# A change to a kernel

A Trainium2 kernel in raw Bass. Each change is traced through the code before it is run; then its result is given, and at the end why.

## The inputs

From the reference program:

~~~python
kernel_name = 'mk_prb_d2_jaxref_r8_631ba5'
~~~

The reference program's inputs, by name, type and shape:

~~~text
L0_attn_x: float32 [2, 1024, 128]
L0_attn_Wq: float32 [128, 128]
L0_attn_bq: float32 [128]
L0_attn_Wk: float32 [128, 128]
L0_attn_bk: float32 [128]
L0_attn_Wv: float32 [128, 128]
L0_attn_bv: float32 [128]
L0_attn_Wo: float32 [128, 128]
L0_attn_bo: float32 [128]
L0_ffn_Wr: float32 [8, 128]
L0_ffn_W1: float32 [8, 128, 512]
L0_ffn_b1: float32 [8, 512]
L0_ffn_W2: float32 [8, 512, 128]
L0_ffn_b2: float32 [8, 128]
L1_attn_Wq: float32 [1024, 128]
L1_attn_Wk: float32 [256, 128]
L1_attn_Wv: float32 [256, 128]
L1_attn_Wo: float32 [128, 1024]
L1_ffn_W_in: float32 [2040, 128]
L1_ffn_b_in: float32 [2040]
L1_ffn_W_out: float32 [128, 2040]
~~~

## The kernel

This version passes the check below. Parts that the changes do not touch are left out, as marked.

~~~python
import math
from contextlib import ExitStack
import numpy as np
import concourse.bass as bass
from concourse import mybir
ALU = mybir.AluOpType
ACT = mybir.ActivationFunctionType
AX = mybir.AxisListType
F32 = mybir.dt.float32
BF16 = mybir.dt.bfloat16
P = 128
B, S, D = 2, 1024, 128
NT = B * S // P
TB = S // P
CH = 512
# ... lines 16 to 19 left out
SHIFT0 = 64
NSH = 3
# ... lines 22 to 34 left out
class Chain:
    def __init__(self, eng, sem, start=0):
        self.eng, self.sem, self.start, self.n = eng, sem, start, 0
    def __call__(self, ins):
        ins.then_inc(self.sem, 1)
        self.n += 1
        self.eng.wait_ge(self.sem, self.start + self.n)
def is_at(n, value):
    return isinstance(n, int) and n == value
def wait(eng, sem, value):
    if not (isinstance(value, int) and value <= 0):
        eng.wait_ge(sem, value)
class Room:
    def __init__(self, nc, ctx, stage):
        self.nc, self.ctx, self.stage = nc, ctx, stage
    def sb(self, name, shape, dt=F32):
        return self.ctx.enter_context(self.nc.sbuf_tensor(f"{self.stage}_{name}", shape, dt))
    def ps(self, name, shape, dt=F32):
        return self.ctx.enter_context(self.nc.psum_tensor(f"{self.stage}_{name}", shape, dt))
    def sem(self, name):
        return self.ctx.enter_context(self.nc.semaphore(f"{self.stage}_{name}"))
# ... lines 56 to 73 left out
def project_layer0(nc, g):
    with ExitStack() as ctx:
# ... lines 76 to 101 left out
        v_ready, v_kept, r_ready = r.sem("v_ready"), r.sem("v_kept"), r.sem("r_ready")
# ... lines 103 to 105 left out
        with nc.Block() as block:
            @block.sync
            def _(sp):
                sp.dma_start(g.x[:, :, :], g.d_x.rearrange("b (j p) d -> p (b j) d", p=P)).then_inc(x_in, 16)
                for dst, src in ((g.ident, g.d_ident), (g.identb, g.d_identb), (wq, g.d_wq0), (wk, g.d_wk0),
                                 (wv, g.d_wv0), (wr, g.d_wr), (bq, g.d_bq0), (bk, g.d_bk0), (bv, g.d_bv0),
                                 (g.maskq, g.d_maskq), (g.maskk, g.d_maskk), (g.desc, g.d_desc)):
# ... lines 113 to 119 left out
                for w, order in enumerate(((0, 1, 0, 1, 2, 0), (0, 0, 1, 1, 0, 2))):
                    for b in range(B):
                        for s, part in enumerate(order):
                            sp.dma_start(g.d_stack0[w, b, :, s * DH0:(s + 1) * DH0, :],
                                         parts[:, w, part, b * S:(b + 1) * S]).then_inc(saved, 16)
                sp.wait_ge(saved, 16 * 2 * B * 6)
            @block.vector
            def _(dve):
# ... lines 128 to 145 left out
                for t in range(NT):
                    dve.wait_ge(v_ready, t + 1)
# ... lines 148 to 152 left out
            def _(act):
                act.wait_ge(var_ready, 1)
                act.activation(rs[:, 1, :], rs[:, 0, :], ACT.Sqrt).then_inc(root_ready, 1)
                for c in range(NCQ):
                    act.wait_ge(turned, c + 1)
                    act.activation(g.xnT[:, c * CH:(c + 1) * CH], ps_t[:, c % 2, :], ACT.Copy).then_inc(xnT_ready, 1)
                act.wait_ge(w_in, 16 * 12)
                for u in range(2 * NCQ):
# ... lines 161 to 171 left out
                    act.activation(parts[:, w, 1, cols], rest[:, u % 2, :], ACT.Copy).then_inc(mid_ready, 1)
            @block.tensor
            def _(pe):
                pe.wait_ge(w_in, 16 * 12)
                for t in range(NT):
# ... lines 177 to 179 left out
                    last = pe.transpose(ps_t[:, (t // 4) % 2, (t % 4) * P:(t % 4 + 1) * P], xn[:, t, :], g.ident[:, :])
# ... lines 181 to 190 left out
                for t in range(NT):
# ... lines 192 to 195 left out
                    pe.matmul(ps_v[:, t % 2, 0:P], g.ones[0:1, :], bv[0:1, :], start=False, stop=True).then_inc(v_ready, 1)
# ... lines 197 to 199 left out
def attend_layer0(nc, g):
    with ExitStack() as ctx:
        r = Room(nc, ctx, "a0")
        NQ = 4
        GR = 4
        GW = P // GR
        q = r.sb("q", [P, NQ, S], BF16)
        k = r.sb("k", [P, NQ, S], BF16)
        v = r.sb("v", [P, 2, TB, GW])
        nil = r.sb("nil", [P, CH], BF16)
        none = r.sb("none", [P, S], BF16)
        top = r.sb("top", [P, TB, 2])
        peak = r.sb("peak", [P, TB])
        left = r.sb("left", [P, TB])
        shift = r.sb("shift", [P, 2, TB, NSH], BF16)
        PW = sum(S - j * P for j in range(TB))
        PO = [sum(S - a * P for a in range(j)) for j in range(TB)]
        prob = r.sb("prob", [P, 2, PW])
        oT = r.sb("oT", [P, S])
        osum = r.sb("osum", [P, TB, VW0])
        rec = r.sb("rec", [P, TB])
        ps_row = r.ps("ps_row", [P, 2, CH])
        ps_col = r.ps("ps_col", [P, 2, S])
        ps_out = r.ps("ps_out", [P, S])
        qk_in = [r.sem(f"qk_in{i}") for i in range(NQ)]
        blank, v_ready = r.sem("blank"), r.sem("v_ready")
        row_ready, row_read = r.sem("row_ready"), r.sem("row_read")
        shift_ready, step = r.sem("shift_ready"), r.sem("step")
# ... lines 228 to 255 stand in the diff
                def load(n, h):
                    stacks = g.d_stack0.rearrange("w b h r n -> w (b h) r n")
                    sp.dma_start(q[0:ROWS0, h, :], stacks[0, bass.ds(n, 1)]).then_inc(qk_in[h], 16)
                    sp.dma_start(k[0:ROWS0, h, :], stacks[1, bass.ds(n, 1)]).then_inc(qk_in[h], 16)
                sp.wait_ge(blank, 2)
                for h in range(NQ):
# ... lines 262 to 293 stand in the diff
                    i, c = UNITS[u]
                    width = min(CH, (i + 1) * P - c * CH)
                    diag = (i + 1) * P <= (c + 1) * CH
                    if u == 0:
                        pe.wait_ge(qk_in[h], i4 * 32 + 32)
                        wait(pe, cleared, i4 * NQ + (h - NQ + 1))
                    wait(pe, row_read, unit - 1)
                    last = pe.matmul(ps_row[:, u % 2, 0:width], q[:, h, i * P:(i + 1) * P],
                                     k[:, h, c * CH:c * CH + width], start=True, stop=True)
                    if diag:
# ... lines 304 to 409 stand in the diff
                    chain(dve.tensor_copy(shift[:, p, :, 1], left[:, :]))
                    dve.tensor_tensor(shift[:, p, :, 2], left[:, :], shift[:, p, :, 1],
                                      ALU.subtract).then_inc(shift_ready, 1)
                def keep(n, base):
                    wait(dve, kept, n)
                    for x in range(2):
                        dve.wait_ge(row_ready, base + (x + 1))
                        grouped = ps_row[:, x, :].rearrange("p (i a w) -> p i w a", a=GR, w=GW)[:, :, 0:VW0, :]
                        dve.tensor_reduce(osum[:, 4 * x:4 * x + 4, :], grouped, AX.X, ALU.add).then_inc(row_read, 1)
                    dve.wait_ge(row_read, base + 2)
                    chain = Chain(dve, rec_ready, n)
                    chain(dve.reciprocal(rec[:, :], osum[:, :, DH0]))
                    b = n // H0
                    o = g.o0[:, bass.ds(b, 1), :, bass.ds((n % H0) * DH0, DH0)]
                    dve.tensor_tensor(o, osum[:, :, 0:DH0],
# ... lines 425 to 435 stand in the diff
                set_up(dve.memset(k[:, :, :], 0.0))
                set_up(dve.memset(k[SHIFT0:SHIFT0 + NSH, :, :], 1.0))
# ... lines 438 to 445 stand in the diff
        w1, w2, b1, w_in = g.w1, g.w2, g.b1, g.experts_in
        hid = r.sb("hid", [P, 2, HC, CH])
        pr = r.sb("pr", [P, NT, NE])
        ta = r.sb("ta", [P, NT, NE])
        tb = r.sb("tb", [P, NT, NE])
        pick = r.sb("pick", [P, NT, NE])
        m1 = r.sb("m1", [P, NT])
        ps_h = r.ps("ps_h", [P, 4, CH])
        ps_y = r.ps("ps_y", [P, 2, 4, P])
        chained = r.sem("chained")
        exp_in, exp_out = r.sem("exp_in"), r.sem("exp_out")
        h_ready, h_read, y_ready, y_read = r.sem("h_ready"), r.sem("h_read"), r.sem("y_ready"), r.sem("y_read")
        NCK = NT * P // CH
        TC = CH // P
        with nc.Block() as block:
            @block.sync
            def _(sp):
                sp.dma_start(g.win[:, :], g.d_win).then_inc(g.trees_in, 16)
                sp.dma_start(g.bin32[:, :], g.d_bin).then_inc(g.trees_in, 16)
                sp.dma_start(g.wout[:, 0:NCH - 1, :], g.d_wout[0:(NCH - 1) * P, :].rearrange(
                    "(c p) d -> p c d", p=P)).then_inc(g.trees_in, 16)
                sp.dma_start(g.wout[0:LASTW, NCH - 1, :], g.d_wout[(NCH - 1) * P:WIDTH, :]).then_inc(g.trees_in, 16)
            @block.tensor
            def _(pe):
                pe.wait_ge(w_in, 48)
                def second(c, e, first):
                    s = c * NE + e
                    pe.wait_ge(h_read, s * HC + HC)
                    if not (first and e < 2):
# ... lines 475 to 480 left out
                def chunk(c, first):
                    for e in range(NE):
                        for hc in range(HC):
                            if not (first and e == 0):
# ... lines 485 to 487 left out
                        if e >= 1:
                            second(c, e - 1, first)
                    second(c, NE - 1, first)
                chunk(0, True)
                with pe.Fori(1, NCK) as c:
                    chunk(c, False)
            @block.scalar
            def _(act):
# ... lines 496 to 498 left out
                def chunk(c, first):
                    for e in range(NE):
                        for hc in range(HC):
                            s = (c * NE + e) * HC + hc
                            act.wait_ge(h_ready, s + 1)
                            if hc == 0 and not (first and e < 2):
# ... lines 505 to 508 left out
                with act.Fori(1, NCK) as c:
                    chunk(c, False)
            @block.vector
            def _(dve):
# ... lines 513 to 515 left out
                def first_of(dst, src):
                    chain(dve.tensor_reduce(m1[:, :], src[:, :, :], AX.X, ALU.max))
                    chain(dve.tensor_tensor(tb[:, :, :], src[:, :, :], wide(m1), ALU.is_ge))
                    chain(dve.tensor_tensor(tb[:, :, :], tb[:, :, :], g.desc[:, :].rearrange(
                        "p (t e) -> p t e", e=NE), ALU.mult))
                    chain(dve.tensor_reduce(m1[:, :], tb[:, :, :], AX.X, ALU.max))
                    chain(dve.tensor_tensor(dst[:, :, :], tb[:, :, :], wide(m1), ALU.is_ge))
                chain(dve.tensor_reduce(m1[:, :], g.logits[:, :, :], AX.X, ALU.max))
                dve.tensor_tensor(ta[:, :, :], g.logits[:, :, :], wide(m1), ALU.subtract).then_inc(exp_in, 1)
                dve.wait_ge(exp_out, 1)
                chain(dve.tensor_reduce(m1[:, :], pr[:, :, :], AX.X, ALU.add))
# ... lines 527 to 548 left out
                with dve.Fori(0, NCK) as c:
                    chunk(c)
def project_layer1(nc, g):
    with ExitStack() as ctx:
# ... lines 553 to 559 left out
        cos = r.sb("cos", [P, S])
        sin = r.sb("sin", [P, S])
        own = r.sb("own", [P, H1 // 2, H1], BF16)
        quantile = r.sb("quantile", [P, 2, TB])
        oT = r.sb("oT", [P, 2, P])
# ... lines 565 to 580 left out
        first = r.sb("first", [P, B, H1 // 2, TB, H1], BF16)
        prod = r.sb("prod", [P, 2, CH], BF16)
        rows = r.sb("rows", [H1, 2, 2 * B, CH])
# ... lines 584 to 596 left out
        v_ready, v_kept = r.sem("v_ready"), r.sem("v_kept")
# ... lines 598 to 602 left out
        stat_ready, mu_ready, spot_ready, sd_ready, done = (r.sem("stat_ready"), r.sem("mu_ready"), r.sem("spot_ready"),
                                                            r.sem("sd_ready"), r.sem("done"))
# ... lines 605 to 608 left out
        MQ = H1 // 2
        KUNITS = [(b, m, half) for b in range(B) for m in range(MK) for half in range(2)]
        QUNITS = [(b, m, half) for b in range(B) for half in range(2) for m in range(MQ)]
        NK, NQU = len(KUNITS), len(QUNITS)
        UNITS = [(b, MQ + m, half) for b, m, half in KUNITS] + QUNITS
        NU = len(UNITS)
# ... lines 615 to 617 left out
        with nc.Block() as block:
            @block.sync
            def _(sp):
# ... lines 621 to 628 left out
                for v, (b, m, half) in enumerate(UNITS):
# ... lines 630 to 636 left out
                for p in range(NBUF):
                    sp.wait_ge(saved[p], 16 * NU // NBUF)
            @block.tensor
            def _(pe):
                pe.wait_ge(w_in, 16 * 10)
                def turn(t):
# ... lines 643 to 645 left out
                    pe.transpose(ps_a[0:NE, t % 2, P:2 * P], g.comb[:, t, :], g.ident[:, :]).then_inc(turned, 1)
# ... lines 647 to 664 left out
                for t in range(NT):
# ... lines 666 to 668 left out
                    pe.matmul(ps_b[:, t % 2, 0:KV1 * DH1], g.xnT[:, t * P:(t + 1) * P], wv[:, :],
                              start=True, stop=True).then_inc(v_ready, 1)
# ... lines 671 to 703 left out
                def gather(u):
# ... lines 705 to 708 left out
                    pe.matmul(ps_b[0:H1, 0, :], own[:, m, :], prod[:, u % 2, :], start=(m == 0), stop=(m == MQ - 1),
                              skip_group_check=True)
# ... lines 711 to 739 left out
                pe.wait_ge(rot_a, NU)
# ... lines 741 to 750 left out
            def _(dve):
# ... lines 752 to 763 left out
                for t in range(NT):
                    b, j = t // TB, t % TB
                    dve.wait_ge(v_ready, t + 1)
# ... lines 767 to 800 left out
                spread, base, trial, floor = (g.search[:, :, kind, :] for kind in range(4))
# ... lines 802 to 810 left out
            def _(pool):
# ... lines 812 to 825 left out
                def place_means(b, n):
                    means = kmean[:, b, n, :].rearrange("p (m i h) -> p m i h", m=1, h=1).broadcast_to([P, 2, TB, H1])
                    mine = own[:, 2 * n:2 * n + 2, :].rearrange("p m (i h) -> p m i h", i=1).broadcast_to([P, 2, TB, H1])
                    pool.tensor_tensor(first[:, b, 2 * n:2 * n + 2, :, :], means, mine, ALU.mult).then_inc(first_ready, 1)
# ... lines 830 to 839 left out
            def _(act):
                for t in range(NT):
# ... lines 842 to 844 left out
                    act.activation(oT[:, t % 2, :], ps_a[:, t % 2, 0:P], ACT.Copy).then_inc(oT_ready, 1)
                    act.activation(cT[:, t % 2, :], ps_a[0:NE, t % 2, P:2 * P], ACT.Copy).then_inc(oT_ready, 1)
                act.wait_ge(var_ready, 1)
                act.activation(rs[:, 1, :], rs[:, 0, :], ACT.Sqrt).then_inc(root_ready, 1)
                for c in range(NCQ):
                    act.wait_ge(xturned, c + 1)
                    act.activation(g.xnT[:, c * CH:(c + 1) * CH], ps_a[:, c % 2, :], ACT.Copy).then_inc(xnT_ready, 1)
                def keep_keys(v):
# ... lines 853 to 855 left out
                    for x in range(2):
                        dst = keys[:, b, 2 * m:2 * m + 2, half * 4:half * 4 + 4, x * DH1:(x + 1) * DH1]
                        act.activation(dst.rearrange("p n t d -> p t n d"), src, ACT.Copy).then_inc(k_kept, 1)
                def keep_gram(s):
# ... lines 860 to 867 left out
                    act.activation(kmean[:, b, :, t], src[:, :, DH1], ACT.Copy, scale=part).then_inc(gram_kept, 1)
                def shorten(u):
# ... lines 870 to 872 left out
                    act.activation(short[:, u % NQB, :], full[:, (NK + u) % NBUF, :], ACT.Copy).then_inc(short_ready, 1)
                def keep_rows(group):
                    act.wait_ge(rows_ready, (group + 1) * MQ)
                    for kind in range(2):
                        act.activation(rows[:, kind, group, :], ps_b[0:H1, kind, :], ACT.Copy).then_inc(rows_kept, 1)
# ... lines 878 to 891 left out
                act.activation(mu[:, :], ps_q[:, 0, NM:2 * NM], ACT.Copy).then_inc(mu_ready, 1)
                act.wait_ge(spot_ready, 1)
                act.activation(sd[:, :], var[:, :], ACT.Sqrt).then_inc(sd_ready, 1)
def attend_layer1(nc, g):
    with ExitStack() as ctx:
        r = Room(nc, ctx, "a1")
        NH = B * H1
# ... lines 899 to 901 left out
        COUNTS = 3
        NB = 16
        NSC = 4
# ... lines 905 to 909 left out
        PW = sum((i + 1) * P for i in range(TB))
# ... lines 911 to 929 left out
        oT = r.sb("oT", [P, S])
# ... lines 931 to 980 left out
        t_ready, t_read, pv_done = r.sem("t_ready"), r.sem("t_read"), r.sem("pv_done")
        oT_ready, proj_ready, x_kept, out_done = r.sem("oT_ready"), r.sem("proj_ready"), r.sem("x_kept"), r.sem("out_done")
        think = r.sem("think")
        def parts_of(n):
            if not isinstance(n, int):
                return True, True, True, True, True
            return n + 1 < NH, 0 <= n < NH, 1 <= n <= NH, 2 <= n <= NH + 1, 3 <= n <= NH + 2
        def sections(eng, section):
            for n in range(-1, NSC):
                section(n, n // NSC, n % NSC)
            with eng.Fori(1, NH // NSC - 1) as i:
                for h in range(NSC):
                    section(i * NSC + h, i, h)
            for n in range(NH - NSC, NH + 3):
                section(n, n // NSC, n % NSC)
# ... lines 996 to 999 left out
        pull, base, trials = search[:, :, 0, :], search[:, :, 1, :], search[:, :, 2:2 + COUNTS, :]
        with nc.Block() as block:
            @block.sync
            def _(sp):
# ... lines 1004 to 1023 left out
                with sp.Fori(1, NH // 2 - 1) as i:
                    for p in range(2):
                        sp.wait_ge(s_ready, (i * 2 + p + 1) * TB)
                        load(i * 2 + 2 + p, p)
                        sp.wait_ge(pv_done, (i * 2 + p - 1) * TU)
                        load_v(i * 2 + p, p)
                for p in range(2):
                    sp.wait_ge(pv_done, (NH - 3 + p) * TU)
# ... lines 1032 to 1038 left out
            def _(pe):
                def scores(n, i2, p, j):
# ... lines 1041 to 1043 left out
                    wait(pe, s_kept, n * TB + (j - 1))
                    width = (i + 1) * P
# ... lines 1046 to 1052 left out
                def turn(n, h, u, x):
# ... lines 1054 to 1057 left out
                    wait(pe, t_read, n * TU + (x - 1))
# ... lines 1059 to 1068 left out
                def weigh(n, n2, p, u, x):
                    if x == 0:
                        wait(pe, x_kept, n * TB)
                        pe.wait_ge(v_in[p], n2 * 16 + 16)
                    pe.wait_ge(t_read, n * TU + (x + 1))
                    a = 0
                    for c, lo, hi in CHUNKS[x]:
                        b = a + hi - lo
                        m = pe.matmul(ps_o[0:VW1, lo // HALF, (lo % HALF) * P:CH], v[:, p, c, :],
                                      kT[:, u % 2, a * P:b * P], start=(c == 0), stop=(c == LAST[lo // HALF]))
                        a = b
                    m.then_inc(pv_done, 1)
# ... lines 1081 to 1089 left out
                def section(n, i4, h):
                    ahead, _, sorting, gating, leaving = parts_of(n)
                    late = not isinstance(n, int) or n + 2 < NH
                    p1 = (h + 1) % 2
                    i2 = i4 * 2 + (h + 1) // 2
                    if is_at(n, -1):
                        scores(0, 0, 0, 0)
                        scores(0, 0, 0, 1)
                    if ahead:
                        scores(n + 1, i2, p1, 2)
                    if leaving:
                        for t in range(6):
                            project(n - 3, t)
                    if ahead:
                        scores(n + 1, i2, p1, 3)
                    if leaving:
                        project(n - 3, 6)
                        project(n - 3, 7)
                    odd = h % 2
                    if gating:
                        turn(n - 2, h + 2, odd, 0)
                        turn(n - 2, h + 2, odd + 1, 1)
                    for x in range(TU):
                        if sorting and x == TU - 1:
                            pe.wait_ge(verdict_ready, n)
                            pe.matmul(ps_t[0:1, 1 - odd, 0:TB], g.ones[:, 0:1], verdict[:, :], start=True,
                                      stop=True).then_inc(flag_back, 1)
                        if gating:
                            weigh(n - 2, i4 * 2 + h // 2 - 1, h % 2, odd + x, x)
                            if x + 2 < TU:
                                turn(n - 2, h + 2, odd + x, x + 2)
                        if ahead and x in (0, 1, 3, 5):
                            scores(n + 1, i2, p1, HALF + (x + 1) // 2)
                        if late and x in (6, 7):
                            scores(n + 2, i4 * 2 + (h + 2) // 2, 1 - p1, x - 6)
# ... lines 1125 to 1128 left out
            def _(pool):
# ... lines 1130 to 1132 left out
                def section(n, i4, h):
                    ahead, counting, sorting, _, _ = parts_of(n)
# ... lines 1135 to 1140 left out
                    def after(number):
# ... lines 1142 to 1168 left out
                    def first_move():
# ... lines 1170 to 1174 left out
                        pool.tensor_tensor(trials[:, p, 1, :], fac[:, :], base[:, p, :], ALU.add).then_inc(moved, 1)
                        pool.wait_ge(moved, n * (COUNTS - 1) + 1)
                        did(pool.tensor_tensor(gap[:, :], trials[:, p, 0, :], trials[:, p, 1, :], ALU.subtract))
                    def second_move():
# ... lines 1179 to 1182 left out
                        number = did(pool.tensor_tensor(cross[:, :], gap[:, :], dc[:, :], ALU.mult))
# ... lines 1184 to 1188 left out
                        number = did(pool.tensor_tensor(den[:, :], square[:, :], reach[:, 1, :], ALU.mult))
                        did(pool.tensor_tensor(cross[:, :], cross[:, :], pull[:, p, :], ALU.add))
                        after(number)
                        number = did(pool.tensor_tensor(fac[:, :], den[:, :], inverse[:, :], ALU.pow))
# ... lines 1193 to 1196 left out
                    def pick():
                        wait(pool, cutoff_ready, n - 1)
# ... lines 1199 to 1206 left out
                    pool.sem_clear(think)
# ... lines 1208 to 1228 left out
            def _(act):
                def count(n, h, c, s):
# ... lines 1231 to 1239 left out
                    wait(act, tallied, n * NTAL + (u - 1))
# ... lines 1241 to 1243 left out
                def gate(n, h, j):
                    i = GATES[j]
                    if j == 0:
                        act.wait_ge(cutoff_ready, n + 1)
                        wait(act, t_ready, n * TU)
                    act.activation(short[:, OFF[i]:OFF[i] + (i + 1) * P], columns(h, i), ACT.Relu, scale=-STEEP,
                                   bias=cutoff[:, h % 2, i:i + 1]).then_inc(gated, 1)
                def weights(n, u, x):
                    act.wait_ge(t_ready, n * TU + (x + 1))
                    wait(act, pv_done, n * TU + (x - 1))
                    act.activation(kT[:, u % 2, :], ps_t[:, u % 2, :], ACT.Exp).then_inc(t_read, 1)
                def copy_out(n):
                    act.wait_ge(pv_done, n * TU + TU)
                    wait(act, proj_ready, n * TB)
                    for x in range(2):
                        act.activation(oT[0:VW1, x * CH:(x + 1) * CH], ps_o[0:VW1, x, :], ACT.Copy).then_inc(oT_ready, 1)
                def section(n, i4, h):
                    _, counting, _, gating, leaving = parts_of(n)
                    odd = h % 2
                    for s in range(TB):
                        if counting:
                            count(n, h, 0, s)
                        if leaving and s == 2:
                            copy_out(n - 3)
                    if gating:
                        for j in range(TB):
                            gate(n - 2, h + 2, j)
                    for s in range(TB):
                        if counting:
                            count(n, h, 1, s)
                        if gating and s % 2:
                            weights(n - 2, odd + s // 2, s // 2)
                    if gating:
                        weights(n - 2, odd + HALF, HALF)
                    for s in range(TB):
                        if counting:
                            count(n, h, 2, s)
                        if gating and s % 2:
                            weights(n - 2, odd + HALF + 1 + s // 2, HALF + 1 + s // 2)
# ... lines 1283 to 1285 left out
            def _(dve):
                def section(n, i4, h):
                    ahead, counting, sorting, gating, leaving = parts_of(n)
# ... lines 1289 to 1296 left out
                    def after(number):
                        dve.wait_ge(step, number)
                    def here():
                        dve.sem_inc(step, 1)
                        made[0] += 1
                        after(made[0])
                    dve.sem_clear(step)
# ... lines 1304 to 1308 left out
                    def sort(i, stage):
                        buf = lows(i)
# ... lines 1311 to 1321 left out
                    def keep_scores(j):
                        i = TILE[j]
                        if j == 0:
                            wait(dve, t_ready, (n - 2) * TU)
                        wait(dve, s_kept, (n + 1) * TB + j)
                        dve.wait_ge(s_ready, (n + 1) * TB + (j + 1))
                        shift = g.search.rearrange("p n k i -> p n (k i)")[:, bass.ds(n + 1, 1), 3 * TB + i:3 * TB + i + 1]
# ... lines 1329 to 1334 left out
                    def do_again(i):
                        w = (i + 1) * P
                        dve.sem_clear(redo)
# ... lines 1338 to 1344 left out
                        top = peak[:, hg % NSC, i:i + 1]
                        chain(dve.tensor_tensor(thr[:, i:i + 1], again[:, ROUNDS - 1, 7:8], top, ALU.subtract))
                        chain(dve.tensor_scalar(columns(hg, i), columns(hg, i), top, None, ALU.subtract))
                    def judge(number):
                        after(number)
                        any_bad = dve.value_load(flag[0:1, TB:TB + 1], min_val=0, max_val=4 * TB * P)
                        with dve.If(any_bad > 0):
                            dve.sem_clear(redo)
# ... lines 1353 to 1374 left out
                    if is_at(n, -1):
# ... lines 1376 to 1378 left out
                        dve.sem_inc(blank, 3)
# ... lines 1380 to 1383 left out
                    if sorting:
                        dve.wait_ge(sifted, n)
                        dve.tensor_reduce(found[:, :], far.rearrange("p c s -> p s c"), AX.X, ALU.min).then_inc(found_ready, 1)
                        dve.tensor_reduce(found2[:, :], low2.rearrange("p c s -> p s c"), AX.X, ALU.max).then_inc(found_ready, 1)
# ... lines 1388 to 1456 left out
                dve.wait_ge(x_kept, NH * TB)
def walk_trees(nc, g):
    with ExitStack() as ctx:
# ... lines 1460 to 1480 left out
        with nc.Block() as block:
            @block.sync
            def _(sp):
# ... lines 1484 to 1488 left out
            def _(pool):
# ... lines 1490 to 1499 left out
            def _(pe):
# ... lines 1501 to 1544 left out
            def _(act):
# ... lines 1546 to 1551 left out
                def turned(t, p, first):
                    for x in range(NCK):
                        act.wait_ge(t_ready, t * NCK + (x + 1))
                        full = 4 * P if x < NCK - 1 else (NCH - 1 - 4 * x) * P
                        if x < NCK - 1:
                            act.activation(mT[:, x % 2, 0:full], ps_t[:, x % 2, 0:full], ACT.Copy).then_inc(t_read, 1)
# ... lines 1558 to 1571 left out
            def _(dve):
# ... lines 1573 to 1579 left out
                def walk(t, p):
# ... lines 1581 to 1586 left out
                    for d in range(DEPTH):
                        lo, nx = 2 ** d - 1, 2 ** (d + 1) - 1
                        here = path[:, :, lo:lo + 2 ** d]
# ... lines 1590 to 1621 left out
        g.ident = r.sb("ident", [P, P])
        g.identb = r.sb("identb", [P, P], BF16)
        g.maskq = r.sb("maskq", [P, P], BF16)
        g.maskk = r.sb("maskk", [P, P], BF16)
# ... lines 1626 to 1682 left out
    for _ in range(60):
# ... lines 1684 to 1724 left out
~~~

## The check

Each version is built for the chip and then run in the instruction-level simulator with its race detector on. The run must end, and the outputs must be finite and agree with the reference within bounds. A version can fail by a data race, a semaphore race, a deadlock, NaN or inf, wrong values, a read of memory that it has not written, or a refusal by the build. The simulator fills memory that was never written with NaN and refuses most reads of bytes that still belong to an earlier tile.

## Change 1, to the kernel above

~~~diff
--- before.py
+++ after.py
@@ -228,28 +228,38 @@
         col_ready, col_read = r.sem("col_ready"), r.sem("col_read")
         pv_done, out_read = r.sem("pv_done"), r.sem("out_read")
         rec_ready, kept = r.sem("rec_ready"), r.sem("kept")
-        cleared = r.sem("cleared")
+        cleared, hidden, calm = r.sem("cleared"), r.sem("hidden"), r.sem("calm")
         NH = B * H0
         SCALE = float(1.0 / (8.0 ** 0.5))
         UNITS = [(i, c) for i in range(TB) for c in range((i * P) // CH + 1)]
         NU = len(UNITS)
+        EARLY = 4
         CU = TB + 1
+        TURN = 6
         STEPS = 4
-        assert NU % 2 == 0 and CU % 2 == 1 and NH % NQ == 0
+        assert NU == 12 and CU % 2 == 1 and NH % NQ == 0
         def row_base(n):
-            if is_at(n, 0):
-                return NU
-            if is_at(n, NH):
-                return row_base(NH - 1) + 2
-            return n * (NU + 2) + (NU - 2)
-        def heads(eng, section):
-            for n in range(NQ):
-                section(n, 0, n)
+            if not isinstance(n, int) or 2 <= n <= NH - 2:
+                return n * (NU + 2) + NU
+            if n < 2:
+                return EARLY + (n + 1) * NU
+            return (NH - 2) * (NU + 2) + NU + {NH - 1: 10, NH: 12, NH + 1: 14}[n]
+        def col_unit(n, j):
+            return n * CU + 1 + j + (1 if j >= TURN and not is_at(n, NH - 1) else 0)
+        def shift_unit(n):
+            return n * CU - CU + 1 + TURN if not is_at(n, 0) else 0
+        def sections(eng, section):
+            for n in range(-1, NQ):
+                section(n, n // NQ, n % NQ)
             with eng.Fori(1, NH // NQ - 1) as i:
                 for h in range(NQ):
                     section(i * NQ + h, i, h)
-            for n in range(NH - NQ, NH + 1):
+            for n in range(NH - NQ, NH + 2):
                 section(n, n // NQ, n % NQ)
+        def parts_of(n):
+            if not isinstance(n, int):
+                return True, True, True, True, True
+            return 0 <= n < NH, 1 <= n <= NH, 2 <= n <= NH + 1, n + 1 < NH, n + 2 < NH
         with nc.Block() as block:
             @block.sync
             def _(sp):
@@ -262,32 +272,48 @@
                     load(h, h)
                 with sp.Fori(1, NH // NQ) as i:
                     for h in range(NQ):
-                        sp.wait_ge(col_ready, i * (NQ * CU) + (h - NQ + 1) * CU)
+                        sp.wait_ge(col_ready, i * (NQ * CU) + (h - NQ + 1) * CU + 1)
                         load(i * NQ + h, h)
             @block.gpsimd
             def _(pool):
-                def values(n, p, first=False):
-                    if not first:
-                        pool.wait_ge(pv_done, n - 1)
+                zero = pool.to_reg(0.0)
+                def values(n, p):
+                    wait(pool, pv_done, n - 1)
                     src = g.v0.rearrange("p n j w -> p n (j w)")[:, bass.ds(n, 1), :]
                     pool.tensor_copy(v[:, p, :, 0:VW0], src.rearrange("p o (j w) -> p (o j) w", w=VW0)).then_inc(v_ready, 1)
+                    pool.wait_ge(v_ready, n + 1)
+                    pool.sem_inc(calm, 1)
                 def clear(n, h):
-                    pool.wait_ge(v_ready, n + 2)
-                    pool.wait_ge(col_ready, n * CU + CU)
+                    pool.wait_ge(col_ready, n * CU + CU + 1)
                     pool.tensor_tensor(q[SHIFT0:SHIFT0 + NSH, h, :], none[SHIFT0:SHIFT0 + NSH, :],
                                        none[SHIFT0:SHIFT0 + NSH, :], ALU.add).then_inc(cleared, 1)
                     pool.wait_ge(cleared, n + 1)
+                    pool.sem_inc(calm, 1)
+                def hide(n, p, j, done):
+                    pool.wait_ge(col_read, col_unit(n, j) + 1)
+                    pool.sem_inc(calm, 1)
+                    pool.wait_ge(calm, done)
+                    diagonal = prob[:, p, PO[j]:PO[j] + P]
+                    pool.affine_select(diagonal, diagonal, [[1, P]], ALU.is_ge, zero, base=0,
+                                       channel_multiplier=-1).then_inc(hidden, 1)
+                def section(n, i4, h):
+                    here, after, _, _, _ = parts_of(n)
+                    done = 0
+                    pool.sem_clear(calm)
+                    if not (is_at(n, -1) or is_at(n, 0)) and (not isinstance(n, int) or n - 1 < NH - NQ):
+                        clear(n - 1, (h - 1) % NQ)
+                        done += 1
+                    if here:
+                        values(n, h % 2)
+                        done += 1
+                        for j in range(TB):
+                            done += 1
+                            hide(n, h % 2, j, done)
+                        pool.wait_ge(hidden, n * TB + TB)
+                        pool.sem_inc(calm, 1)
+                        pool.wait_ge(calm, done + 1)
                 pool.wait_ge(blank, 4)
-                values(0, 0, True)
-                values(1, 1, True)
-                clear(0, 0)
-                values(2, 0)
-                clear(1, 1)
-                values(3, 1)
-                with pool.Fori(1, NH // NQ) as i:
-                    for h in range(NQ):
-                        clear(i * NQ + (h - 2), (h + 2) % NQ)
-                        values(i * NQ + h, h % 2)
+                sections(pool, section)
             @block.tensor
             def _(pe):
                 def row_unit(n, i4, h, unit, u):
@@ -304,106 +330,136 @@
                         last = pe.matmul(ps_row[:, u % 2, width - P:width], g.identb[:, :], g.maskq[:, :],
                                          start=False, stop=True, skip_group_check=True)
                     last.then_inc(row_ready, 1)
+                def column(n, p, h, j):
+                    unit = col_unit(n, j)
+                    if is_at(n, 0) and j == 0:
+                        pe.wait_ge(col_read, 1)
+                    else:
+                        wait(pe, col_read, unit - 1)
+                    buf = ((p + 1) % 2 + (unit - n * CU - 1)) % 2
+                    n_q = S - j * P
+                    for c in range(0, n_q, CH):
+                        w = min(CH, n_q - c)
+                        m = pe.matmul(ps_col[:, buf, c:c + w], k[:, h, j * P:(j + 1) * P],
+                                      q[:, h, j * P + c:j * P + c + w], start=True, stop=True)
+                    m.then_inc(col_ready, 1)
+                def turn_shift(n, p):
+                    wait(pe, col_read, shift_unit(n) - 1)
+                    pe.wait_ge(shift_ready, n + 1)
+                    for i in range(TB):
+                        m = pe.matmul(ps_col[0:NSH, p, i * P:(i + 1) * P], shift[:, p, i, :], g.identb[:, :],
+                                      start=True, stop=True)
+                    m.then_inc(col_ready, 1)
                 def pv(n, p, x):
                     bank = 0 if x == 1 else 1
                     if x == 0:
                         pe.wait_ge(v_ready, n + 1)
                         wait(pe, out_read, n)
-                        pe.wait_ge(col_read, n * CU + (GR + 1))
-                    if x == 2:
-                        pe.wait_ge(col_read, n * CU + CU)
-                    if x == 1:
-                        for a in range(1, GR):
-                            pe.matmul(ps_out[a * GW:(a + 1) * GW, 0:CH], nil[:, 0:GW], nil[:, :],
-                                      start=True, stop=True)
+                        pe.wait_ge(col_read, col_unit(n, GR - 1) + 1)
+                    else:
+                        pe.wait_ge(hidden, n * TB + x * GR)
                     for a in range(GR):
                         j = a if x < 2 else a + GR
                         lo, hi = max(j * P, bank * CH), (bank + 1) * CH
                         m = pe.matmul(ps_out[a * GW:(a + 1) * GW, lo:hi], v[:, p, j, :],
                                       prob[:, p, PO[j] + lo - j * P:PO[j] + hi - j * P],
-                                      start=(x == 0 or (x == 1 and a == 0)), stop=True, skip_group_check=True)
+                                      start=(x < 2), stop=True, skip_group_check=True)
                     if x == 2:
                         m.then_inc(pv_done, 1)
+                def turn_out(n, unit):
+                    pe.wait_ge(out_read, n + 1)
+                    for x in range(2):
+                        pe.wait_ge(row_read, unit + (x - 1))
+                        for i in range(4):
+                            m = pe.transpose(ps_row[:, x, i * P:(i + 1) * P],
+                                             oT[:, (4 * x + i) * P:(4 * x + i + 1) * P], g.ident[:, :])
+                        m.then_inc(row_ready, 1)
                 def section(n, i4, h):
+                    here, after, late, next1, next2 = parts_of(n)
                     p = h % 2
-                    rows = not (is_at(n, NH - 1) or is_at(n, NH))
-                    ahead = iter(range(NU if rows else 0))
-                    def rows_ahead(count):
-                        for u in [u for _, u in zip(range(count), ahead)]:
-                            nh = (h + 1) % NQ
-                            row_unit(n + 1, i4 + (h + 1) // NQ, nh, row_base(n) + u, u)
-                    if not is_at(n, NH):
-                        wait(pe, col_read, n * CU - 1)
-                        pe.wait_ge(shift_ready, n + 1)
-                        for i in range(TB):
-                            m = pe.matmul(ps_col[0:NSH, p % 2, i * P:(i + 1) * P], shift[:, p, i, :], g.identb[:, :],
-                                          start=True, stop=True)
-                        m.then_inc(col_ready, 1)
-                    rows_ahead(2)
-                    for j in range(TB):
-                        if not is_at(n, NH):
-                            wait(pe, col_read, n * CU + j)
-                            if j == 0:
-                                pe.wait_ge(col_read, n * CU + 1)
-                            buf = (p + j + 1) % 2
-                            n_q = S - j * P
-                            for c in range(0, n_q, CH):
-                                w = min(CH, n_q - c)
-                                m = pe.matmul(ps_col[:, buf, c:c + w], k[:, h, j * P:(j + 1) * P],
-                                              q[:, h, j * P + c:j * P + c + w], start=True, stop=True)
-                                if c == 0:
-                                    m = pe.matmul(ps_col[:, buf, 0:P], g.identb[:, :], g.maskk[:, :],
-                                                  start=False, stop=True, skip_group_check=True)
-                            m.then_inc(col_ready, 1)
-                        rows_ahead(2)
-                        if j in (0, 2, 4) and not is_at(n, 0):
-                            pv(n - 1, 1 - p, j // 2)
-                    rows_ahead(NU)
-                    if not is_at(n, 0):
-                        pe.wait_ge(out_read, n)
-                        base = row_base(n) + (NU if rows else 0)
-                        for x in range(2):
-                            pe.wait_ge(row_read, base + (x - 1))
-                            for i in range(4):
-                                m = pe.transpose(ps_row[:, x, i * P:(i + 1) * P],
-                                                 oT[:, (4 * x + i) * P:(4 * x + i + 1) * P], g.ident[:, :])
-                            m.then_inc(row_ready, 1)
+                    base = row_base(n)
+                    first = base + (2 if late else 0)
+                    def rows1(u):
+                        if next1:
+                            row_unit(n + 1, i4 + (h + 1) // NQ, (h + 1) % NQ, first + (u - EARLY), u)
+                    def rows2(u):
+                        if next2:
+                            row_unit(n + 2, i4 + (h + 2) // NQ, (h + 2) % NQ, first + (NU - EARLY) + u, u)
+                    def col(j):
+                        if here:
+                            column(n, p, h, j)
+                    def weigh(x):
+                        if after:
+                            pv(n - 1, 1 - p, x)
+                    col(0)
+                    if late:
+                        turn_out(n - 2, base)
+                    rows1(4)
+                    rows1(5)
+                    weigh(0)
+                    rows1(6)
+                    rows1(7)
+                    col(1)
+                    rows1(8)
+                    rows1(9)
+                    col(2)
+                    weigh(1)
+                    rows1(10)
+                    rows1(11)
+                    col(3)
+                    col(4)
+                    weigh(2)
+                    col(5)
+                    if next1:
+                        turn_shift(n + 1, 1 - p)
+                    rows2(0)
+                    rows2(1)
+                    col(6)
+                    rows2(2)
+                    col(7)
+                    rows2(3)
                 pe.wait_ge(blank, 4)
-                for u in range(NU):
+                for a in range(1, GR):
+                    pe.matmul(ps_out[a * GW:(a + 1) * GW, 0:CH], nil[:, 0:GW], nil[:, :], start=True, stop=True)
+                for u in range(EARLY):
                     row_unit(0, 0, 0, u, u)
-                heads(pe, section)
+                sections(pe, section)
             @block.scalar
             def _(act):
                 def section(n, i4, h):
+                    here, after, late, next1, _ = parts_of(n)
                     p = h % 2
-                    if not is_at(n, NH):
-                        act.wait_ge(col_ready, n * CU + 1)
-                        act.activation(q[SHIFT0:SHIFT0 + NSH, h, :], ps_col[0:NSH, p, :], ACT.Copy).then_inc(col_read, 1)
                     for j in range(TB):
-                        if not is_at(n, NH):
-                            act.wait_ge(col_ready, n * CU + (j + 2))
+                        if here:
+                            unit = col_unit(n, j)
+                            buf = ((p + 1) % 2 + (unit - n * CU - 1)) % 2
+                            act.wait_ge(col_ready, unit + 1)
                             if j == 0:
                                 wait(act, pv_done, n - 1)
-                            act.activation(prob[:, p, PO[j]:PO[j] + S - j * P], ps_col[:, (p + j + 1) % 2, 0:S - j * P],
+                            act.activation(prob[:, p, PO[j]:PO[j] + S - j * P], ps_col[:, buf, 0:S - j * P],
                                            ACT.Exp, scale=SCALE).then_inc(col_read, 1)
-                        if j == 5 and not is_at(n, 0):
-                            act.wait_ge(pv_done, n)
-                            if not is_at(n, 1):
-                                act.wait_ge(row_ready, row_base(n - 1) + (2 if is_at(n, NH) else NU + 2))
-                            act.activation(oT[:, :], ps_out[:, :], ACT.Copy).then_inc(out_read, 1)
-                heads(act, section)
+                        if j == TURN - 1 and next1:
+                            act.wait_ge(col_ready, shift_unit(n + 1) + 1)
+                            act.activation(q[SHIFT0:SHIFT0 + NSH, (h + 1) % NQ, :], ps_col[0:NSH, 1 - p, :],
+                                           ACT.Copy).then_inc(col_read, 1)
+                    if after:
+                        act.wait_ge(pv_done, n)
+                        if late:
+                            act.wait_ge(row_ready, row_base(n) + 2)
+                        act.activation(oT[:, :], ps_out[:, :], ACT.Copy).then_inc(out_read, 1)
+                sections(act, section)
             @block.vector
             def _(dve):
-                def peaks(n, p, base):
+                def reduce_rows(u, unit):
+                    i, c = UNITS[u]
+                    width = min(CH, (i + 1) * P - c * CH)
+                    dve.wait_ge(row_ready, unit + 1)
+                    dve.tensor_reduce(top[:, i, c:c + 1], ps_row[:, u % 2, 0:width], AX.X, ALU.max).then_inc(row_read, 1)
+                def shifts(n, p, end):
                     chain = Chain(dve, step, n * STEPS)
-                    for u, (i, c) in enumerate(UNITS):
-                        width = min(CH, (i + 1) * P - c * CH)
-                        dve.wait_ge(row_ready, base + (u + 1))
-                        m = dve.tensor_reduce(top[:, i, c:c + 1], ps_row[:, u % 2, 0:width], AX.X, ALU.max)
-                        m.then_inc(row_read, 1)
-                    dve.wait_ge(row_read, base + NU)
+                    dve.wait_ge(row_read, end)
                     chain(dve.tensor_tensor(peak[:, :], top[:, :, 0], top[:, :, 1], ALU.max))
-                    wait(dve, col_ready, n * CU - (2 * CU - 1))
+                    wait(dve, col_ready, n * CU - 2 * CU - (CU - TURN - 2))
                     chain(dve.tensor_scalar(shift[:, p, :, 0], peak[:, :], -1.0, None, ALU.mult))
                     chain(dve.scalar_tensor_tensor(left[:, :], peak[:, :], -1.0, shift[:, p, :, 0], ALU.mult,
                                                    ALU.subtract))
@@ -425,11 +481,18 @@
                                       rec[:, :].rearrange("p (i o) -> p i o", o=1).broadcast_to([P, TB, DH0]),
                                       ALU.mult).then_inc(kept, 1)
                 def section(n, i4, h):
-                    rows = not (is_at(n, NH - 1) or is_at(n, NH))
-                    if rows:
-                        peaks(n + 1, 1 - h % 2, row_base(n))
-                    if not is_at(n, 0):
-                        keep(n - 1, row_base(n) + (NU if rows else 0))
+                    _, _, late, next1, next2 = parts_of(n)
+                    base = row_base(n)
+                    first = base + (2 if late else 0)
+                    if late:
+                        keep(n - 2, base)
+                    if next1:
+                        for u in range(EARLY, NU):
+                            reduce_rows(u, first + (u - EARLY))
+                        shifts(n + 1, 1 - h % 2, first + (NU - EARLY))
+                    if next2:
+                        for u in range(EARLY):
+                            reduce_rows(u, first + (NU - EARLY) + u)
                 set_up = Chain(dve, blank)
                 dve.memset(q[:, :, :], 0.0)
                 dve.memset(top[:, :, :], -3.0e38)
@@ -438,8 +501,9 @@
                 set_up(dve.memset(v[:, :, :, :], 0.0))
                 dve.memset(none[:, :], 0.0)
                 set_up(dve.memset(nil[:, :], 0.0))
-                peaks(0, 0, 0)
-                heads(dve, section)
+                for u in range(EARLY):
+                    reduce_rows(u, u)
+                sections(dve, section)
 def run_experts(nc, g):
     with ExitStack() as ctx:
         r = Room(nc, ctx, "ex")
~~~

### Trace

1. Hunks in order.
- Adds semaphores `hidden`, `calm`; `EARLY=4`, `TURN=6`; new `row_base`, `col_unit`, `shift_unit`, `sections` (n = -1..NH+1), `parts_of`.
- SP: the reload wait on `col_ready` gains 1.
- Pool: `values`, `clear`, new `hide` (`affine_select` on the diagonals of `prob`), `calm` cleared per section.
- PE: `column` (mask matmul removed, `buf` computed), `turn_shift`.
- PE: `pv` waits on `hidden`, `start=(x < 2)`; `nil` matmuls move to the prologue; `turn_out`; new section order.
- ACT: shift copy after j=5 for head n+1; `oT` copy at section end.
- DVE: `reduce_rows`, `shifts`, changed `col_ready` wait.
- DVE: section order and prologue.

H0 is in lines left out; NH=32 serves as the example. CU=9, NU=12.

2. Column units. Unit 0 is shift(0). Section n holds columns 9n+1..9n+6, shift(n+1) at `shift_unit(n+1)`=9n+7, columns 9n+8, 9n+9. The last head has 280..287 without a shift. PE and ACT issue the same order. `buf` equals unit parity: (p+1+k)%2 for unit 9n+1+k, and 9n+7 has parity 1-p, which `turn_shift(n + 1, 1 - p)` uses. Each writer waits `col_read >= unit-1`, so unit-2, the last reader of that two-bank buffer, is finished. Column (n,0) needs the shift copy, count 9n-1; it waits 9n, or 1 for n=0. Section -1 has h=3, p=1: shift goes to `ps_col[0:3, 0]` and `q[.., 0, :]`, as head 0 needs.

3. Row units. Prologue 0..3; section -1 base 4 (4..15); section 0 base 16; section 1 base 28; section 2 base 2·14+12=40, matching 28+12. Middle: n=10, base 152, 14 units. Section 30: base 432, 2+8 units; 442, 444, 446 follow with 2 each, matching the table {10,12,14}. All bases are even, so `u % 2` is the unit parity and `row_read >= unit-1` frees the bank. DVE consumes keep, units 4..11, units 0..3, the order PE produces. In section -1, i4=-1 gives `row_unit(0, 0, 0, …)` and `row_unit(1, 0, 1, …)`.

4. `top`. Can head n+2's early reductions overwrite `top[:, 0:4, 0]` before `peak` reads it? `chain(dve.tensor_tensor(peak…))` waits for completion first. The read follows `wait_ge(row_read, end)`, covering all twelve reductions of the head.

5. `shift[:, p]`. Writer `shifts(n)`, earlier reader `turn_shift(n-2)` at unit 9n-20, count 9n-19; the wait is 9n-18-1=9n-19. For n=2 the value is -1 and the wait vanishes, while shift(0) needs count 1. Is that a race? ACT waits `col_ready` 1 and raises `col_read` 1; PE waits for that at `column(0,0)`, then issues the row units of section 0, whose `row_ready` DVE awaits before section 1. That chain of semaphores orders the two.

6. `q`, `k` slots. SP reloads after count 9(m+1)+1, head m's last column being unit 9m+9. `clear(m)` waits the same count. Clears run for m=0..27 (`n - 1 < NH - NQ`); `row_unit` for head 31 waits `cleared` 28, the final value. ACT's copy into the shift rows follows `shift_ready`, hence all row units of that head and their `cleared` wait.

7. `prob`. `hide(n,j)` waits `col_read >= col_unit+1`. `pv` x=0 waits only for column 3's Exp: it reads from offset 512-128j, for j=3 PO[3]+128..PO[3]+640=PO[4], touching no diagonal. x=1 waits `hidden` 8n+4, x=2 waits 8n+8. Can the fifth select meet the wait for four? The Trainium skill, "GPSIMD Engine Reference", says an instruction completes when all eight cores are done, and a core starts instruction N+1 after its share of N; so the fifth cannot complete before the fourth. The selects touch disjoint bytes. ACT rewrites `prob[:, p]` after `pv_done >= n-1`, raised after `hidden` 8(n-2)+8.

8. Mask value. By the arguments, the predicate is column − partition ≥ 0, query ≥ key, with fill 0: the causal weight. The operand is fp32 SBUF, which Pool can reach; the Trainium skill does not say more of `affine_select`. Exp now sees unmasked future scores minus the causal maximum; overflow needs a gap near 88·√8≈250, and input magnitudes are in lines left out.

9. `ps_out`. x=1 writes quadrant a, columns 128a..512, each with `start=True`. Who supplies columns below 128a? The prologue `nil` matmuls write zeros to quadrants 1..3 of bank 0 after `blank` 4. The Trainium skill, "PSUM — Partial Sum Buffer", says a first matmul clears bits, not data, per bank and quadrant, so the zeros persist for every head. x=2 accumulates in bank 1, where x=0 set bits on columns 512..1024. `pv(n)` waits `out_read` n; ACT copies after `pv_done` n and, when late, `row_ready` base+2, after `turn_out(n-2)` has read `oT`. `turn_out(m)` waits `out_read` m+1.

10. `calm`. Section 1: clear to 0, `clear` 1, `values` 2, `hide` j raises to 3+j and waits `done`=3+j; the end raises to 11 and waits 11. Section 0 runs one lower throughout. The last wait covers every increment before the next `sem_clear`. Only Pool's own stream touches it. Sections -1, 32, 33 only clear.

11. Cycles. PE section n needs: `out_read` n-1 (ACT end of n-1, needing `pv_done` n-1 from PE section n-1); `hidden` 8n and `v_ready` n (Pool section n-1, needing `col_read` 9n+1, whose column PE issued in n-1); `shift_ready` n+2 (DVE after row units issued earlier in section n); load n+2 and `cleared` n-1 (head n-2's columns). Pool's `values(n)` and ACT's j=0 need `pv_done` n-1, from the previous section. Every dependency points backwards. All heads are kept, head 31 in section 33.

12. Removed waits. The x=2 `col_read` wait is implied by `hidden`. `clear`'s `v_ready` wait now sits in `values`. Space is unchanged.

13. `buf` inside `Fori`. `unit - n * CU - 1` has a loop value on both sides; arithmetically it is a constant. Whether the builder folds it or accepts it as a plain index of `ps_col` is not visible in the printed lines; its value is right either way.

14. Weighing. No printed line gives a certain fault. Open points, by order met: a build refusal over `buf` or `affine_select`, then overflow in the unmasked Exp. The riskiest new access is PE reading diagonals rewritten by Pool, closed by `pe.wait_ge(hidden, n * TB + x * GR)`. The forecast is a pass, with refusal by the build as the main alternative.

Verdict before the run: it passes the check (chance of passing: 57 in 100).

### Result

The version passed the check. It also gave the right result on a Trainium2 chip.

## Why change 1 passed

A near version failed with a data race:

~~~text
RaceCondition: Serialization hazard (Pool instruction with Q7 core 4 reading SBUF partitions 64-79 then Pool instruction with Q7 core 0 reading SBUF partitions 64-79): the earlier instruction is Pool instruction #14 and engine Pool is only synchronized with Pool instructions through #4 when the current instruction issues; two Q7 cores both reading, or both writing, the same 16 SBUF partitions at the same time can corrupt data and hang the Pool engine (seen on trn2 hardware). Make the Pool engine wait for the earlier instruction's completion before it issues the current one.
Earlier instruction:
[cut]
~~~

From that version to this one (the hunks that bear on the fault; one other is left out):

~~~diff
--- before.py
+++ after.py
@@ -282,10 +282,16 @@
                     src = g.v0.rearrange("p n j w -> p n (j w)")[:, bass.ds(n, 1), :]
                     pool.tensor_copy(v[:, p, :, 0:VW0], src.rearrange("p o (j w) -> p (o j) w", w=VW0)).then_inc(v_ready, 1)
+                    pool.wait_ge(v_ready, n + 1)
+                    pool.sem_inc(calm, 1)
                 def clear(n, h):
                     pool.wait_ge(col_ready, n * CU + CU + 1)
                     pool.tensor_tensor(q[SHIFT0:SHIFT0 + NSH, h, :], none[SHIFT0:SHIFT0 + NSH, :],
                                        none[SHIFT0:SHIFT0 + NSH, :], ALU.add).then_inc(cleared, 1)
-                def hide(n, p, j):
+                    pool.wait_ge(cleared, n + 1)
+                    pool.sem_inc(calm, 1)
+                def hide(n, p, j, done):
                     pool.wait_ge(col_read, col_unit(n, j) + 1)
+                    pool.sem_inc(calm, 1)
+                    pool.wait_ge(calm, done)
                     diagonal = prob[:, p, PO[j]:PO[j] + P]
                     pool.affine_select(diagonal, diagonal, [[1, P]], ALU.is_ge, zero, base=0,
@@ -293,10 +299,18 @@
                 def section(n, i4, h):
                     here, after, _, _, _ = parts_of(n)
+                    done = 0
+                    pool.sem_clear(calm)
                     if not (is_at(n, -1) or is_at(n, 0)) and (not isinstance(n, int) or n - 1 < NH - NQ):
                         clear(n - 1, (h - 1) % NQ)
+                        done += 1
                     if here:
                         values(n, h % 2)
+                        done += 1
                         for j in range(TB):
-                            hide(n, h % 2, j)
+                            done += 1
+                            hide(n, h % 2, j, done)
+                        pool.wait_ge(hidden, n * TB + TB)
+                        pool.sem_inc(calm, 1)
+                        pool.wait_ge(calm, done + 1)
                 pool.wait_ge(blank, 4)
                 sections(pool, section)
~~~

The weakest place was Pool's own queue. The message states the rule: two Q7 cores both reading, or both writing, the same 16 SBUF partitions at once can corrupt data and hang Pool. The Trainium skill, "GPSIMD Engine Reference", says that consecutive Pool instructions are no barrier between cores.

Cores count from the operand's start partition. `clear` reads `none[SHIFT0:SHIFT0 + NSH, :]` with `SHIFT0 = 64`, so core 0 serves partitions 64-79. The copy in `values` and the `affine_select` in `hide` start at 0, so core 4 serves them.

The message shows core 4, then core 0: a full-width instruction (#14), then `clear`. The pair is likely a select of section 0 and `clear(0, 0)` in section 1. There `clear` waited only on `col_ready`, which PE raises without waiting for that head's selects.

This version ends each section that has selects with `pool.wait_ge(hidden, n * TB + TB)`, 8 for section 0, so all selects are complete before the next `clear`. `pool.wait_ge(v_ready, n + 1)` covers the copy, and `pool.wait_ge(cleared, n + 1)` covers the reverse order.

Before the change `attend_layer0` had no selects; `clear` was fenced by `pool.wait_ge(v_ready, n + 2)` and the `cleared` wait. A version with these waits but without `calm`: not run. The near version on a chip: not run.

The trace in hindsight. Steps 2 to 11 decided the forecast by closing the counts and cycles, but the trace missed the risk that the near version exposes. Step 10 counted `calm` and never mentioned `pool.wait_ge(hidden, n * TB + TB)`. Step 12 noted the moved `v_ready` wait without its purpose. Step 7 cleared the selects as "disjoint bytes" and did not compare them with `clear`, which starts at partition 64. Step 14 named PE's read of the diagonals as the riskiest access.

NH=32 was assumed from left-out lines; step 8 lacked the input magnitudes. The result settles steps 8 and 13: the build accepts `buf` and `affine_select`, and the unmasked Exp leaves the outputs right for these inputs.

To carry over. When a change adds or reorders Pool compute instructions, list each operand's start partition. Where neighbours map different Q7 cores to the same 16 partitions, check for a wait on the earlier instruction's completion in both orders, even if the bytes are disjoint.
